# A change to a kernel

A Trainium2 kernel in raw Bass. Each change is traced through the code before it is run; then its result is given, and at the end why.

## The inputs

From the reference program:

~~~python
kernel_name = 'mk_flamingo_gated_d2_seqx_r4_1fc200'
~~~

The reference program's inputs, by name, type and shape:

~~~text
x: float32 [32, 256, 256]
ctx_2048: float32 [32, 120, 512]
mask_BxS2_if0: int32 [32, 120]
g_xattn: float32 [2]
g_ffn: float32 [2]
L0_xattn_w_qkv: float32 [768, 256]
L0_xattn_w_proj: float32 [256, 256]
L0_xattn_b_proj: float32 [256]
L0_ffn_weight: float32 [256, 256]
L0_ffn_bias: float32 [256]
L1_xattn_W_in: float32 [256, 256]
L1_xattn_b_in: float32 [256]
L1_xattn_g_res: float32 [256]
L1_xattn_g_init: float32 [512]
L1_ffn_rhs: float32 [256, 256]
~~~

## The kernel

This version passes the check below. Parts that the changes do not touch are left out, as marked.

~~~python
import math
from contextlib import ExitStack
import concourse.bass as bass
from concourse import mybir
F32 = mybir.dt.float32
BF16 = mybir.dt.bfloat16
I32 = mybir.dt.int32
ALU = mybir.AluOpType
ACT = mybir.ActivationFunctionType
AX = mybir.AxisListType
def flamingo_two_layers(
    nc: bass.Bass,
# ... lines 13 to 28 left out
):
    NB, S, C = x.shape
    NP, CC = ctx_2048.shape[1:]
    P = 128
    T = S // P
    KT = C // P
    H = 16
    D = C // H
    HU = H // 2
    KEYS = S + NP
    KEYP = 3 * P
    NKT = KEYP // P
    FC = S + KEYS
    SLOTS = 6
    KR = SLOTS * D
    KM = KR + 3
    VW = 32
    HG = 4
    NG = H // HG
    HS = NG * NKT * 2
    SR = 3
# ... lines 50 to 54 left out
    ROUND = 1.5 * 2.0 ** 23
    FAR = 16.0
    DT = -math.log(-math.expm1(-0.001))
    BCOEF = math.exp(-0.001)
# ... lines 59 to 62 left out
    plug_dram = nc.dram_tensor("plugs", (NB, S), F32, kind="Internal").ap()
    input_dram = nc.dram_tensor("recurrence_input", (NB, NP, C), F32, kind="Internal").ap()
    x_rows = x.rearrange("b (t p) c -> b p t c", p=P)
    out_rows = out.rearrange("b (t p) c -> b p t c", p=P)
    with ExitStack() as ctx:
        def sb(name, shape, dt=F32):
            return ctx.enter_context(nc.sbuf_tensor(name, shape, dt))
        def ps(name, shape, dt=F32):
            return ctx.enter_context(nc.psum_tensor(name, shape, dt))
        def sem(name):
            return ctx.enter_context(nc.semaphore(name))
        xs = sb("xs", [P, NB, T, C])
        ident = sb("ident", [P, P])
        identb = sb("identb", [P, P], BF16)
        ones = sb("ones", [P, P])
        onesb = sb("onesb", [P, P], BF16)
# ... lines 79 to 85 stand in the diff
        tg = sb("tg", [P, 4])
        wqkvT = sb("wqkvT", [P, KT, 3 * C])
        wprojT = sb("wprojT", [P, KT, C])
        winT = sb("winT", [P, KT, C])
        w0T = sb("w0T", [P, KT, C], BF16)
        w1q = sb("w1q", [P, KT, C], BF16)
        w1s = sb("w1s", [P, C])
        gres_c = sb("gres_c", [P, KT])
        bias_p = sb("bias_p", [P, C])
        bias_0 = sb("bias_0", [P, C])
        ginit = sb("ginit", [P, C])
        small = sb("small", [P, 24])
# ... lines 98 to 100 left out
        qk = sb("qk", [P, 2, FC])
        parts = sb("parts", [P, 2, 3, FC], BF16)
        q6 = sb("q6", [P, 4, HU, S], BF16)
        k6 = sb("k6", [P, 4, HU, KEYP], BF16)
        v = sb("v", [P, 2, NKT, H, VW])
        probs = sb("probs", [P, PR, 2 * S])
        cx = sb("cx", [P, 2, CC])
# ... lines 108 to 114 left out
        attn = sb("attn", [P, T, C])
# ... lines 116 to 123 left out
        lens_i = sb("lens_i", [NB, NP], I32)
        lens = sb("lens", [NB, NP])
        ends = sb("ends", [NB, NP])
        endsT = sb("endsT", [P, NB])
        plug = sb("plug", [P, 2, S])
        iota_n = sb("iota_n", [P, 1])
        sel = sb("sel", [P, 2 * NB], BF16)
# ... lines 131 to 133 left out
        st_ps = [ps(f"st_ps{i}", [P, 512]) for i in range(SR)]
        ms_ps = [ps(f"ms_ps{i}", [P, 512]) for i in range(2)]
        pv_ps = ps("pv_ps", [P, 512])
        misc = ps("misc", [P, 512])
        aux = ps("aux", [P, 512])
# ... lines 139 to 151 stand in the diff
        k6_ones = k6[KR:KM, :, :, :].rearrange("p r h k -> p (r h k)").bitcast(F32)
        KON = 4 * HU * KEYP // 2
        ONES_PAIR = 1.0 + 0x3F80 * 2.0 ** -23
        def again(lo, n, shape):
            return stage[:, lo:lo + n].rearrange(shape, t=T, c=C)
# ... lines 157 to 174 left out
        row1 = sb("row1", [1, 4])
        mv23 = sb("mv23", [P, 2, T, 2])
# ... lines 177 to 184 stand in the diff
        d_neg = [sem(f"d_neg{i}") for i in range(4)]
        d_dep = [sem(f"d_dep{i}") for i in range(2)]
# ... lines 187 to 189 left out
        s_hots = sem("s_hots")
        s_plugs = sem("s_plugs")
        s_dist = sem("s_dist")
# ... lines 193 to 199 stand in the diff
        s_nrm = sem("s_nrm")
        s_xn = sem("s_xn")
        s_xb = sem("s_xb")
        s_split = sem("s_split")
# ... lines 204 to 207 left out
        s_red = sem("s_red")
        s_negc = sem("s_negc")
        s_st = sem("s_st")
# ... lines 211 to 245 left out
        def wait(e, semaphore, value):
            if not isinstance(value, int) or value > 0:
                e.wait_ge(semaphore, value)
# ... lines 249 to 254 stand in the diff
            "xT": (0, 1, 1, 2), "q": (0, 2, 4, 2), "k": (0, 8, 4, 2), "proj": (0, 14, 4, -1), "v": (0, 20, 4, 1),
            "kcT": (1, 2, 1, 2), "o3": (1, 4, 1, -1), "aT": (1, 6, 1, -1), "neg1": (1, 8, 1, 0), "o0": (1, 9, 1, 0),
            "o1": (1, 16, 1, 0), "neg0": (1, 20, 1, 1), "o2": (1, 22, 1, 0),
        }
        AT = {
            "cxp": 0, "xnT": 0, "copy_o": 2, "kc": 4, "csq": 4, "q": 6, "aT": 6, "neg1": 8, "xn": 12, "k": 11, "decay": 12,
            "vcx": 14, "neg0": 20, "v": 23,
# ... lines 262 to 267 stand in the diff
            mine = [(u, off) for m, u, _, off in JOBS.values() if m == bank]
            if isinstance(b, int):
                n = sum(live(i + off) for i in range(FIRST, b) for _, off in mine)
                return n + sum(live(b + off) for u, off in mine if u < at)
# ... lines 272 to 274 left out
        def wait_taken(e, b, name):
            e.wait_ge(s_free[JOBS[name][0]], job_no(b, name) + 1)
# ... lines 277 to 284 left out
        def iterations(e, body, setup={}):
            for b in range(FIRST, LOOP0):
                body(b // 2, b % 2)
                if b in setup:
                    setup[b]()
            with e.Fori(LOOP0 // 2, LOOP1 // 2) as i:
                body(i, 0)
# ... lines 292 to 324 stand in the diff
                sp.dma_start(gres_c[:, k:k + 1], g_res[k * P:(k + 1) * P].rearrange("(p o) -> p o", o=1)).then_inc(d_w, 16)
            sp.dma_start(cx[0:NP, 1, :], ctx_2048[1]).then_inc(d_cx[1], 16)
            def stack(B, par, m):
                r = 2 * par + m
# ... lines 329 to 335 stand in the diff
                            sp.dma_start(q6[rows, r, :, :], parts[:, m, part, 0:S]).then_inc(d_stack[r], 16)
                        if K_PART[slot] == part:
                            sp.dma_start(k6[rows, r, :, 0:KEYS], parts[:, m, part, S:FC]).then_inc(d_stack[r], 16)
            def body(i, par):
                b, opp = i * 2 + par, 1 - par
                if live(b):
                    own_wait_taken(sp, b, "neg1")
                    sp.dma_start(q6[KR:KM, 2 * par + 1, :, :], negT[:, 1, :]).then_inc(d_neg[2 * par + 1], 16)
                if live(b + 5):
                    sp.wait_ge(s_stat0, (b + 4) * 4)
                    sp.dma_start(xs[:, b + 5, :, :], x_rows[b + 5]).then_inc(d_x[opp], 16)
# ... lines 347 to 352 stand in the diff
                    sp.wait_ge(d_plugs, 16)
                if live(b):
                    if live(b - 2):
                        sp.wait_ge(s_plug, b - 1)
                    sp.dma_start(plug[0:NP, par, :], plug_dram[b].partition_broadcast(NP)).then_inc(d_plug[par], 16)
# ... lines 358 to 372 left out
        def pool_attention(pool):
# ... lines 374 to 382 left out
            for c, value in enumerate((128.0 - ROUND, -ROUND, -128.0)):
                pool.memset(cst[:, c:c + 1], value).then_inc(s_const, 1)
            pool.memset(mv23[:, :, :, :], 1.0).then_inc(s_const, 1)
            pool.memset(gath[:, :, :], 1.0).then_inc(s_const, 1)
            pool.memset(mhalf[:, :], -0.5).then_inc(s_const, 1)
            pool.iota(iota_i[:, :], pattern=[[1, S]], base=0, channel_multiplier=0).then_inc(s_const, 1)
            pool.iota(iota_pi[:, :], pattern=[[0, 1]], base=0, channel_multiplier=1).then_inc(s_const, 1)
# ... lines 390 to 407 stand in the diff
                own_wait(pool, s_red, (B * H + (m + 1) * HU) * T)
                if live(B - 1):
                    own_wait_full(pool, b - 1, "neg1" if m else "neg0")
                pool.tensor_scalar(negp[:, m, :, 0, :], f, 1.0, 0.0, ALU.mult, ALU.add).then_inc(s_negc, 1)
                own_wait(pool, s_negc, c + 1)
                pool.tensor_tensor(f, f, negp[:, m, :, 0, :], ALU.subtract).then_inc(s_negc, 1)
                own_wait(pool, s_negc, c + 2)
                pool.tensor_scalar(negp[:, m, :, 1, :], f, 1.0, 0.0, ALU.mult, ALU.add).then_inc(s_negc, 1)
                own_wait(pool, s_negc, c + 3)
# ... lines 417 to 423 stand in the diff
                if live(b + 1):
                    own_wait(pool, d_stack[2 * opp + m], (i + (par + 1) // 2) * STACK + STACK)
                pool.tensor_scalar(parts[:, m, 0, :], f, 1.0, 0.0, ALU.mult, ALU.add).then_inc(s_split, 1)
                own_wait(pool, s_split, c + 1)
                pool.tensor_tensor(f, f, parts[:, m, 0, :], ALU.subtract).then_inc(s_split, 1)
                own_wait(pool, s_split, c + 2)
# ... lines 430 to 432 left out
            def body(i, par):
# ... lines 434 to 460 left out
                    split(b, 0, i, par, opp)
# ... lines 462 to 467 stand in the diff
                    split_neg(b + 1, 0, b)
# ... lines 469 to 475 stand in the diff
                    pool.tensor_copy(mv1[:, bass.ds((b - 1) * T, T), :], mvt[:, :, :]).then_inc(s_std, 1)
# ... lines 477 to 517 stand in the diff
                    g, k, pair = u // (2 * NKT), u // 2 % NKT, u % 2
                    r = 2 * par + 2 * u // HS
                    if u % (HS // 2) == 0:
                        pe.wait_ge(d_neg[r], i * 16 + 16)
                    wait(pe, s_exp, b * HS + u - SR + 1)
                    for j in range(2):
                        h = (g * HG + pair * 2 + j) % HU
                        mm = pe.matmul(st_ps[u % SR][:, j * S:(j + 1) * S], k6[0:KM, r, h, k * P:(k + 1) * P],
# ... lines 526 to 549 left out
                def make(name, part, off):
                    bank, _, parts_of, _ = JOBS[name]
# ... lines 552 to 554 left out
                    if name == "xT":
                        pe.wait_ge(s_xn, (b + 3) * 2)
                        for t in range(T):
                            for k in range(KT):
                                mm = pe.transpose(misc[:, k * S + t * P:k * S + (t + 1) * P],
                                                  xn[:, par, t, k * P:(k + 1) * P], ident[:, :])
                    elif name in ("q", "k"):
# ... lines 562 to 568 stand in the diff
                    elif name == "v":
                        mm = pe.matmul(misc[:, x0 * C:(x0 + 1) * C], xnT[:, opp, x1, x0 * P:(x0 + 1) * P],
                                       wqkvT[:, x1, 2 * C:3 * C], start=(x1 == 0), stop=(x1 == KT - 1), skip_group_check=True)
                    elif name == "proj":
                        if part == 0:
                            wait_taken(pe, b, "aT")
                        mm = pe.matmul(misc[:, x0 * C:(x0 + 1) * C], attnT[:, x1, x0 * P:(x0 + 1) * P],
                                       wprojT[:, x1, :], start=(x1 == 0), stop=(x1 == KT - 1), skip_group_check=True)
                    elif name == "kcT":
                        pe.wait_ge(s_cxp, b + 3)
                        for m in range(2):
                            mm = pe.transpose(aux[:, m * P:m * P + NP], cxp[0:NP, m * P:(m + 1) * P], ident[0:NP, 0:NP])
# ... lines 581 to 605 left out
                for u in range(HS):
# ... lines 607 to 610 left out
                    for name, (_, at, n, off) in JOBS.items():
                        if at <= u < at + n and live(b + off):
                            make(name, u - at, off)
# ... lines 614 to 616 left out
                    elif u % (2 * NKT) == 1 and u > 1 and live(b):
# ... lines 618 to 638 stand in the diff
                    for a in range(4):
# ... lines 640 to 694 stand in the diff
                    m = h // HU
                    if h % HU == 0 and t == 0 and live(B - 1):
                        dve.wait_ge(s_negc, ((B - 1) * 2 + m) * 4 + 4)
                    dve.wait_ge(s_ms, (B * H + h) * T + t + 1)
                    dve.tensor_reduce(neg[:, m, t, h % HU:h % HU + 1], ms_ps[t][:, 0:KEYS], AX.X, ALU.max,
                                      negate=True).then_inc(s_red, 1)
# ... lines 701 to 714 left out
                for u in range(HS):
# ... lines 716 to 750 left out
                    if isinstance(b, int) and b == LAST and u == HS - 1:
                        dve.tensor_reduce(mx1[:, bass.ds((b - 1) * T, T)], xs[:, b - 1, :, :], AX.X, ALU.max).then_inc(s_x1, 1)
                        dve.tensor_reduce(mn1[:, bass.ds((b - 1) * T, T)], xs[:, b - 1, :, :], AX.X, ALU.min).then_inc(s_x1, 1)
                    if u == AT["gath"] and live(b):
                        dve.wait_ge(s_dist, b + 1)
                        if live(b - 2):
# ... lines 757 to 780 stand in the diff
                    act.wait_ge(s_st, b * HS + u + 1)
                    wait(act, s_pv, b * (HS // 2) + (u - PR) // 2 + 1)
                    act.activation(probs[:, u % PR, :], st_ps[u % SR][:, :], ACT.Exp).then_inc(s_exp, 1)
# ... lines 784 to 793 left out
                for u in range(HS):
                    if u == AT["cxp"] and live(b + 2):
# ... lines 796 to 798 left out
                        for m in range(2):
                            ins = act.copy(cxp[0:NP, m * P:(m + 1) * P].rearrange("p (d h) -> p d h", h=HU),
                                           cx[0:NP, par, m * P:(m + 1) * P].rearrange("p (h d) -> p d h", d=D))
                        ins.then_inc(s_cxp, 1)
                    if u == AT["xnT"] and live(b + 2):
                        wait_full(act, b, "xT")
                        act.copy(xnT[:, par, :, :], misc[:, :].rearrange("p (k r) -> p k r", r=S)).then_inc(s_free[0], 1)
# ... lines 806 to 808 left out
                        copy_o(b, (u - AT["copy_o"]) // 6 - 1)
# ... lines 810 to 816 stand in the diff
                        if live(b):
                            act.wait_ge(s_u, b * 4 + 1)
                        act.activation(cjunk[0:NP, :], cx[0:NP, opp, :], ACT.Square, accum_out=csq[0:NP, 0:1]).then_inc(s_csq, 1)
                    if u == AT["q"] and live(b + 2):
                        wait_full(act, b, "q")
                        act.mul(qk[:, :, 0:S], misc[:, :].rearrange("p (m r) -> p m r", m=2), SCALE).then_inc(s_free[0], 1)
# ... lines 823 to 844 left out
                    if u == AT["vcx"] and live(b + 1):
# ... lines 846 to 848 left out
                        act.copy(v[0:NP, opp, T, :, 0:D], cx[0:NP, opp, C:CC].rearrange("p (h d) -> p h d", d=D)).then_inc(s_vcx, 1)
                    if u == AT["neg0"] and live(b + 1):
                        neg_rows(b + 1, i + (par + 1) // 2, opp, 0)
                    if u == AT["v"] and live(b + 1):
                        wait_full(act, b, "v")
                        act.wait_ge(s_vcx, b + 2)
# ... lines 855 to 861 stand in the diff
        def row_iterations(e, body):
            for n in range(ROW_PEEL):
                body(n // 2, n % 2)
            with e.Fori(ROW_PEEL // 2, NB // 2) as i:
                body(i, 0)
# ... lines 867 to 872 left out
        def sync_rows(sp):
            for q in d_dep + d_pow:
                sp.wait_ge(q, NB // 2 * 16)
            def body(i, par):
# ... lines 877 to 890 left out
        def pool_rows(pool):
# ... lines 892 to 924 left out
            row_iterations(pool, body)
        def tensor_rows(pe):
            pe.wait_ge(s_glob, 5)
            pe.transpose(misc[0:1, 0:P], am1[:, 0:1], ident[:, :]).then_inc(s_glob, 1)
# ... lines 929 to 934 stand in the diff
                    for t in range(T):
                        for k in range(KT):
                            mm = pe.transpose(bank[:, k * S + t * P:k * S + (t + 1) * P], rows[:, t, k * P:(k + 1) * P], identity[:, :])
                    mm.then_inc(done, 1)
                def product(bank, rowsT, w, done):
                    for t in range(T):
                        for k in range(KT):
                            mm = pe.matmul(bank[:, t * C:(t + 1) * C], rowsT[:, k, t * P:(t + 1) * P], w[:, k, :],
# ... lines 943 to 959 left out
                if live(n - MM1):
# ... lines 961 to 964 left out
                    for t in range(T):
# ... lines 966 to 968 left out
                        mm = pe.matmul(m1_ps[q][:, t * C:(t + 1) * C], gath[0:NP + 1, q, t * P:(t + 1) * P],
# ... lines 970 to 977 left out
                if live(n - MM2):
# ... lines 979 to 981 left out
                    product(m2_ps[q], q3T, w1q, r_m2)
            row_iterations(pe, body)
# ... lines 984 to 989 stand in the diff
            dve.scalar_tensor_tensor(am2[:, :], mn1[:, :], -1.0, nm1[:, :], ALU.mult, ALU.subtract).then_inc(s_glob, 1)
# ... lines 991 to 1148 left out
~~~

## The check

Each version is built for the chip and then run in the instruction-level simulator with its race detector on. The run must end, and the outputs must be finite and agree with the reference within bounds. A version can fail by a data race, a semaphore race, a deadlock, NaN or inf, wrong values, a read of memory that it has not written, or a refusal by the build. The simulator fills memory that was never written with NaN and refuses most reads of bytes that still belong to an earlier tile.

## Change 1, to the kernel above

~~~diff
--- before.py
+++ after.py
@@ -79,7 +79,7 @@
         ones2 = sb("ones2", [P, S])
         mhalf = sb("mhalf", [P, NB * T])
         iota_i = sb("iota_i", [P, S], I32)
-        iota_s = sb("iota_s", [P, S])
+        iota_s = sb("iota_s", [P, S], BF16)
         iota_pi = sb("iota_pi", [P, 1], I32)
         iota_p = sb("iota_p", [P, 1])
         gates = sb("gates", [P, 4])
@@ -139,13 +139,16 @@
         stage = probs[:, :, :].rearrange("p r c -> p (r c)")
         st_qkv = stage[:, 0:6 * C].rearrange("p (o c) -> p o c", c=C)
         st_proj = stage[:, 6 * C:8 * C].rearrange("p (o c) -> p o c", c=C)
-        st_in = stage[:, 8 * C:10 * C].rearrange("p (o c) -> p o c", c=C)
-        st_w0 = stage[:, 10 * C:12 * C].rearrange("p (o c) -> p o c", c=C)
-        st_w1 = stage[:, 12 * C:14 * C].rearrange("p (o c) -> p o c", c=C)
-        st_tmp = stage[:, 14 * C:16 * C].rearrange("p (o c) -> p o c", c=C)
-        st_b = attn[:, :, :].bitcast(BF16).rearrange("p t c -> p (t c)")
-        w0b = st_b[:, 0:2 * C].rearrange("p (o c) -> p o c", c=C)
-        w1b = st_b[:, 2 * C:4 * C].rearrange("p (o c) -> p o c", c=C)
+        q_stage = q6[:, 0:2, :, :].rearrange("p r h c -> p (r h c)").bitcast(F32)
+        k_stage = k6[:, 0:2, :, :].rearrange("p r h c -> p (r h c)").bitcast(F32)
+        st_w1 = q_stage[:, 0:2 * C].rearrange("p (o c) -> p o c", c=C)
+        st_w0 = q_stage[:, 2 * C:4 * C].rearrange("p (o c) -> p o c", c=C)
+        st_in = q_stage[:, 4 * C:6 * C].rearrange("p (o c) -> p o c", c=C)
+        st_tmp = q_stage[:, 6 * C:8 * C].rearrange("p (o c) -> p o c", c=C)
+        st_q = k_stage[:, 0:2 * C].rearrange("p (o c) -> p o c", c=C)
+        st_gt = k_stage[:, 2 * C:4 * C].rearrange("p (o c) -> p o c", c=C)
+        w0b = k_stage[:, 4 * C:5 * C].bitcast(BF16).rearrange("p (o c) -> p o c", c=C)
+        w1b = k_stage[:, 5 * C:6 * C].bitcast(BF16).rearrange("p (o c) -> p o c", c=C)
         hots = xs[:, NB - NB // 4:NB, :, :].rearrange("p b t c -> p (b t c)").bitcast(BF16).rearrange("p (b r) -> p b r", r=S)
         steps = xs[0:NB, NB - NB // 4 - 2, :, :]
         plugs = xs[0:NB, NB - NB // 4 - 1, 0, :]
@@ -177,8 +180,20 @@
         rn23 = sb("rn23", [P, 4, 2, T])
         am3 = sb("am3", [P, 2, T])
         ls3 = sb("ls3", [P, 2, T])
-        d_w0 = sem("d_w0")
+        d_qkv = sem("d_qkv")
+        d_gate = sem("d_gate")
+        d_bias = sem("d_bias")
+        d_proj = sem("d_proj")
         d_w = sem("d_w")
+        d_row = sem("d_row")
+        s_wqkv = sem("s_wqkv")
+        s_bias = sem("s_bias")
+        s_ends = sem("s_ends")
+        s_wproj = sem("s_wproj")
+        s_split0 = sem("s_split0")
+        s_bound = sem("s_bound")
+        s_row_pe = sem("s_row_pe")
+        s_row = sem("s_row")
         d_x = [sem(f"d_x{i}") for i in range(2)]
         d_cx = [sem(f"d_cx{i}") for i in range(2)]
         d_stack = [sem(f"d_stack{i}") for i in range(4)]
@@ -193,7 +208,6 @@
         s_const = sem("s_const")
         s_k6 = sem("s_k6")
         s_set_pe = sem("s_set_pe")
-        s_set_v = sem("s_set_v")
         s_set_a = sem("s_set_a")
         s_stat0 = sem("s_stat0")
         s_rn0 = sem("s_rn0")
@@ -249,6 +263,8 @@
         def own_wait(e, semaphore, value):
             e.wait_ge(semaphore, value)
             e.sem_inc(s_waits)
+        def splits(B, m):
+            return 0 if isinstance(B, int) and B * 2 + m == 0 else (B * 2 + m - 1) * 4
         def live(b):
             return not isinstance(b, int) or 0 <= b < NB
         JOBS = {
@@ -262,6 +278,8 @@
             "stats0": 1, "aggr0": 2, "norm": 4, "update": 18, "stats1": 19, "aggr1": 23, "mx": 8, "mn": 7, "gath": 21,
         }
         FIRST, LAST = -3, NB
+        HOTS = 4
+        HOT0 = HS - 1 - NB // HOTS
         LOOP0, LOOP1 = 2, NB - 6
         def job_no(b, name):
             bank, at = JOBS[name][:2]
@@ -292,33 +310,33 @@
                 body(i, 1)
             for b in range(LOOP1, LAST + 1):
                 body(b // 2, b % 2)
+        N_IDENT = 4
+        N_IOTA = 17
+        N_SEL = 20
+        N_V = 22
         N_CONST = 24
-        N_EARLY = 17
-        N_W0 = 6
-        N_W = 9
+        N_W = 5
+        N_ROW = 3
+        ROW_DONE = 17
         STACK = 2 * SLOTS * 16
         block = ctx.enter_context(nc.Block())
         def sync_attention(sp):
-            sp.dma_start(st_qkv, w_qkv.rearrange("(o p) c -> p o c", p=P)).then_inc(d_w0, 16)
-            sp.dma_start(xs[:, 0, :, :], x_rows[0]).then_inc(d_x[0], 16)
+            sp.dma_start(st_qkv, w_qkv.rearrange("(o p) c -> p o c", p=P)).then_inc(d_qkv, 16)
+            for dst, src in ((gates[:, 0:2], g_xattn.partition_broadcast(P)), (gates[:, 2:4], g_ffn.partition_broadcast(P))):
+                sp.dma_start(dst, src).then_inc(d_gate, 16)
+            sp.dma_start(cx[0:NP, 0, :], ctx_2048[0]).then_inc(d_cx[0], 16)
+            sp.dma_start(xs[:, 1, :, :], x_rows[1]).then_inc(d_x[1], 16)
             for dst, src in (
-                (gates[:, 0:2], g_xattn.partition_broadcast(P)),
-                (gates[:, 2:4], g_ffn.partition_broadcast(P)),
                 (bias_p[:, :], b_proj.partition_broadcast(P)),
                 (bias_0[:, :], b_ternary.partition_broadcast(P)),
                 (ginit[:, :], g_init[0:C].partition_broadcast(P)),
             ):
-                sp.dma_start(dst, src).then_inc(d_w0, 16)
-            sp.dma_start(cx[0:NP, 0, :], ctx_2048[0]).then_inc(d_cx[0], 16)
-            sp.dma_start(xs[:, 1, :, :], x_rows[1]).then_inc(d_x[1], 16)
+                sp.dma_start(dst, src).then_inc(d_bias, 16)
+            sp.dma_start(st_proj, w_proj.rearrange("(o p) c -> p o c", p=P)).then_inc(d_proj, 16)
             for dst, src in (
-                (st_w1, w_int8.rearrange("(o p) c -> p o c", p=P)),
-                (st_w0, w_ternary.rearrange("(o p) c -> p o c", p=P)),
-                (st_proj, w_proj.rearrange("(o p) c -> p o c", p=P)),
-                (st_in, w_in.rearrange("(o p) c -> p o c", p=P)),
+                (lens_i[:, :], patch_lens),
                 (u_in[NP:NP + 1, 0, :], b_in.rearrange("(o c) -> o c", o=1)),
                 (u_in[NP:NP + 1, 1, :], b_in.rearrange("(o c) -> o c", o=1)),
-                (lens_i[:, :], patch_lens),
             ):
                 sp.dma_start(dst, src).then_inc(d_w, 16)
             for k in range(KT):
@@ -329,7 +347,10 @@
                 U = B * 2 + m
                 wait(sp, s_st, (U - 3) * (HS // 2))
                 for part, steps in ((0, 1), (1, 3), (2, 4)):
-                    sp.wait_ge(s_split, U * 4 + steps)
+                    if isinstance(B, int) and B == 0 and m == 1:
+                        sp.wait_ge(s_split0, steps)
+                    else:
+                        sp.wait_ge(s_split, splits(B, m) + steps)
                     for slot in range(SLOTS):
                         rows = slice(slot * D, slot * D + D)
                         if Q_PART[slot] == part:
@@ -347,6 +368,10 @@
                 if live(b + 1):
                     own_wait(sp, s_u, (b + 1) * 4 + 4)
                     sp.dma_start(input_dram[b + 1], u_in[0:NP, opp, :]).then_inc(d_dep[opp], 16)
+                if isinstance(b, int) and b == NB - 1:
+                    sp.wait_ge(s_st, (NB - 1) * HS)
+                    for dst, src in ((st_in, w_in), (st_w1, w_int8), (st_w0, w_ternary)):
+                        sp.dma_start(dst, src.rearrange("(o p) c -> p o c", p=P)).then_inc(d_row, 16)
                 if isinstance(b, int) and b == 0:
                     sp.wait_ge(s_plugs, 3)
                     sp.dma_start(plug_dram, plugs).then_inc(d_plugs, 16)
@@ -390,18 +415,17 @@
             pool.wait_ge(s_const, 15)
             pool.tensor_copy(iota_s[:, :], iota_i[:, :]).then_inc(s_const, 1)
             pool.tensor_copy(iota_p[:, :], iota_pi[:, :]).then_inc(s_const, 1)
-            pool.memset(k6[0:KR, :, :, KEYS:KEYP], 0.0).then_inc(s_const, 1)
-            pool.wait_ge(s_const, 18)
-            pool.memset(k6_ones[:, KON // 2:], ONES_PAIR).then_inc(s_const, 1)
-            pool.wait_ge(s_const, 19)
-            pool.memset(v[:, :, :, :, D:VW], 0.0).then_inc(s_const, 1)
-            pool.wait_ge(s_const, 20)
-            pool.memset(v[:, :, :, :, D:D + 1], 1.0).then_inc(s_const, 1)
             pool.tensor_scalar(iota_n[:, :], iota_p[:, :], -1.0, 0.0, ALU.mult, ALU.add).then_inc(s_const, 1)
             pool.memset(sel[:, :], 0.0).then_inc(s_const, 1)
-            pool.wait_ge(s_const, 23)
+            pool.wait_ge(s_const, 19)
             pool.memset(sel[:, NB:NB + 1], 1.0).then_inc(s_const, 1)
-            pool.wait_ge(s_set_v, 3)
+            def values_pad():
+                pool.memset(v[:, :, :, :, D:VW], 0.0).then_inc(s_const, 1)
+                pool.wait_ge(s_const, 21)
+                pool.memset(v[:, :, :, :, D:D + 1], 1.0).then_inc(s_const, 1)
+            def keys_pad():
+                pool.memset(k6[0:KR, :, :, KEYS:KEYP], 0.0).then_inc(s_const, 1)
+                pool.memset(k6_ones[:, KON // 2:], ONES_PAIR).then_inc(s_const, 1)
             def split_neg(B, m, b):
                 f = neg[:, m, :, :]
                 c = (B * 2 + m) * 4
@@ -417,7 +441,7 @@
                 pool.tensor_tensor(negp[:, m, :, 2, :], f, negp[:, m, :, 1, :], ALU.subtract).then_inc(s_negc, 1)
             def split(b, m, i, par, opp):
                 f = qk[:, m, :]
-                c = (b + 2) * 8 + m * 4
+                c = splits(b + 2, m)
                 own_wait_taken(pool, b, "q")
                 own_wait_taken(pool, b, "kcT")
                 own_wait_taken(pool, b, "k")
@@ -462,6 +486,8 @@
                 if live(b + 3):
                     B = b + 3
                     pool.wait_ge(s_xn, B * 2 + 2)
+                    if isinstance(b, int) and B == 0:
+                        pool.wait_ge(s_bias, 3)
                     for t in range(T):
                         pool.tensor_tensor(xs[:, B, t, :], xs[:, B, t, :], bias_p[:, :], ALU.add).then_inc(s_xb, 1)
                 if live(b + 1):
@@ -469,7 +495,7 @@
                 if live(b):
                     own_wait(pool, d_plug[par], i * 16 + 16)
                     pool.tensor_scalar(plug[0:NP, par, :], plug[0:NP, par, :], 0.0, iota_n[0:NP, :], ALU.add, ALU.add).then_inc(s_dist, 1)
-                if live(b + 2):
+                if live(b + 2) and live(b + 1):
                     split(b, 1, i, par, opp)
                 if live(b - 1):
                     own_wait(pool, s_x1, (b - 1) * 6 + 4)
@@ -477,41 +503,48 @@
                     pool.tensor_scalar(rs[:, :], mvt[:, :, 1], 1.0, LN_EPS, ALU.mult, ALU.add).then_inc(s_std, 1)
                     own_wait(pool, s_std, (b - 1) * 3 + 2)
                     pool.tensor_tensor(rs1[:, bass.ds((b - 1) * T, T)], rs[:, :], mhalf[:, 0:T], ALU.pow).then_inc(s_std, 1)
-            iterations(pool, body)
+            iterations(pool, body, {-3: values_pad, -2: keys_pad})
         def tensor_attention(pe):
-            pe.wait_ge(s_const, N_EARLY)
-            pe.wait_ge(d_w0, N_W0 * 16)
+            pe.wait_ge(s_const, N_IDENT)
+            pe.wait_ge(d_qkv, 16)
             for k in range(KT):
                 for o in range(3 * C // P):
                     bank, at = (st_ps[k], o) if o < 4 else (st_ps[2], k * 2 + o - 4)
                     mm = pe.transpose(bank[:, at * P:(at + 1) * P], st_qkv[:, o, k * P:(k + 1) * P], ident[:, :])
             mm.then_inc(s_set_pe, 1)
             def setup():
-                pe.wait_ge(d_w, N_W * 16)
-                for bank, src in ((ms_ps[0], st_proj), (ms_ps[1], st_in), (pv_ps, st_w1)):
-                    for k in range(KT):
+                pe.wait_ge(d_proj, 16)
+                for k in range(KT):
+                    for o in range(C // P):
+                        mm = pe.transpose(pv_ps[:, k * C + o * P:k * C + (o + 1) * P], st_proj[:, o, k * P:(k + 1) * P], ident[:, :])
+                mm.then_inc(s_set_pe, 1)
+                pe.wait_ge(s_ends, 4)
+                pe.transpose(st_ps[0][0:NP, 0:NB], ends[:, :], ident[0:NB, 0:NB]).then_inc(s_set_pe, 1)
+            def row_weights(u):
+                if u == 7:
+                    pe.wait_ge(d_row, N_ROW * 16)
+                    pe.wait_ge(s_red, NB * H * T)
+                    for bank, src in ((ms_ps[0], st_in), (ms_ps[1], st_w1)):
+                        for k in range(KT):
+                            for o in range(C // P):
+                                mm = pe.transpose(bank[:, k * C + o * P:k * C + (o + 1) * P], src[:, o, k * P:(k + 1) * P], ident[:, :])
+                        mm.then_inc(s_row_pe, 1)
+                if u == 11:
+                    pe.wait_ge(s_row, 2)
+                    pe.matmul(ms_ps[0][:, 0:1], ones[:, :], small[:, 0:1], start=True, stop=True).then_inc(s_row_pe, 1)
+                if u == 16:
+                    pe.wait_ge(s_row, 9)
+                    for o in range(C // P):
+                        mm = pe.matmul(ms_ps[0][:, C + o * P:C + (o + 1) * P], ones[:, :], st_tmp[:, o, 0:P], start=True, stop=True)
+                    mm.then_inc(s_row_pe, 1)
+                if u == 22:
+                    pe.wait_ge(s_row, 15)
+                    for half_, wb in ((0, w0b), (1, w1b)):
                         for o in range(C // P):
-                            mm = pe.transpose(bank[:, k * C + o * P:k * C + (o + 1) * P], src[:, o, k * P:(k + 1) * P], ident[:, :])
-                    mm.then_inc(s_set_pe, 1)
-                pe.wait_ge(s_set_v, 8)
-                pe.transpose(st_ps[0][0:NP, 0:NB], ends[:, :], ident[0:NB, 0:NB]).then_inc(s_set_pe, 1)
-                pe.wait_ge(s_set_v, 12)
-                pe.matmul(st_ps[1][:, 0:1], ones[:, :], small[:, 0:1], start=True, stop=True).then_inc(s_set_pe, 1)
-                pe.wait_ge(s_set_v, 19)
-                for o in range(C // P):
-                    mm = pe.matmul(ms_ps[0][:, o * P:(o + 1) * P], ones[:, :], st_tmp[:, o, 0:P], start=True, stop=True)
-                mm.then_inc(s_set_pe, 1)
-                pe.wait_ge(s_set_v, 25)
-                for o in range(C // P):
-                    for k in range(KT):
-                        pe.transpose(pv_ps[:, :].bitcast(BF16)[:, k * C + o * P:k * C + (o + 1) * P],
-                                     w0b[:, o, k * P:(k + 1) * P], identb[:, :])
-                        mm = pe.transpose(ms_ps[1][:, :].bitcast(BF16)[:, k * C + o * P:k * C + (o + 1) * P],
-                                          w1b[:, o, k * P:(k + 1) * P], identb[:, :])
-                mm.then_inc(s_set_pe, 1)
-                pe.wait_ge(s_set_v, 27)
-                pe.wait_ge(s_k6, 1)
-                pe.wait_ge(s_const, N_CONST)
+                            for k in range(KT):
+                                at = half_ * KT * C + k * C + o * P
+                                mm = pe.transpose(ms_ps[1][:, :].bitcast(BF16)[:, at:at + P], wb[:, o, k * P:(k + 1) * P], identb[:, :])
+                    mm.then_inc(s_row_pe, 1)
             def body(i, par):
                 b, opp = i * 2 + par, 1 - par
                 def scores_t(u):
@@ -562,7 +595,7 @@
                         if name == "q" and part == 0:
                             wait_taken(pe, b, "xT")
                             if not live(b + 1):
-                                pe.wait_ge(s_set_v, 4)
+                                pe.wait_ge(s_wqkv, 1)
                         at = (name == "k") * C + x0 * P
                         mm = pe.matmul(misc[:, x0 * S:(x0 + 1) * S], wqkvT[:, x1, at:at + P], xnT[:, par, x1, :],
                                        start=(x1 == 0), stop=(x1 == KT - 1), skip_group_check=True)
@@ -618,21 +651,24 @@
                         for k in range(NKT):
                             attend(b, par, (u // (2 * NKT) - 1) * NKT + k)
                     all_scores(others)
-            def boundaries():
-                pe.wait_ge(s_hots, NB)
-                for j in range(NB):
-                    mm = pe.matmul(pv_ps[0:NB, 0:S], sel[0:NP, NB - j:2 * NB - j], hots[0:NP, j, :],
-                                   start=(j == 0), stop=(j == NB - 1))
-                mm.then_inc(s_set_pe, 1)
-            iterations(pe, body, {-2: setup, -1: boundaries})
+                    if isinstance(b, int) and b == -1 and u >= HOT0 + 1:
+                        if u == HOT0 + 1:
+                            pe.wait_ge(s_wproj, 1)
+                            pe.wait_ge(s_const, N_SEL)
+                        pe.wait_ge(s_hots, (u - HOT0) * HOTS)
+                        for j in range((u - HOT0 - 1) * HOTS, (u - HOT0) * HOTS):
+                            mm = pe.matmul(pv_ps[0:NB, 0:S], sel[0:NP, NB - j:2 * NB - j], hots[0:NP, j, :],
+                                           start=(j == 0), stop=(j == NB - 1), skip_group_check=True)
+                        if u == HS - 1:
+                            mm.then_inc(s_bound, 1)
+                    if isinstance(b, int) and b == NB - 1:
+                        row_weights(u)
+            def padded():
+                pe.wait_ge(s_k6, 1)
+                pe.wait_ge(s_const, N_CONST)
+            iterations(pe, body, {-2: setup, -1: padded})
         def vector_attention(dve):
             dve.memset(k6_ones[:, 0:KON // 2], ONES_PAIR).then_inc(s_k6, 1)
-            dve.wait_ge(d_w0, N_W0 * 16)
-            dve.wait_ge(s_const, N_EARLY)
-            dve.wait_ge(s_set_a, 1)
-            for vec, gate in ((bias_p, 0), (bias_0, 2)):
-                dve.tensor_scalar(vec[:, :], vec[:, :], tg[:, gate:gate + 1], None, ALU.mult).then_inc(s_set_v, 1)
-            dve.tensor_scalar(ginit[:, :], ginit[:, :], BCOEF, None, ALU.mult).then_inc(s_set_v, 1)
             def weights_qkv():
                 dve.wait_ge(s_set_pe, 1)
                 for k in range(KT):
@@ -640,55 +676,98 @@
                         dve.tensor_copy(wqkvT[:, k, a * P:(a + 1) * P].rearrange("p (d h) -> p d h", h=HU),
                                         st_ps[k][:, a * P:(a + 1) * P].rearrange("p (h d) -> p d h", d=D))
                     ins = dve.tensor_copy(wqkvT[:, k, 2 * C:], st_ps[2][:, k * C:(k + 1) * C])
-                ins.then_inc(s_set_v, 1)
+                ins.then_inc(s_wqkv, 1)
+                dve.wait_ge(s_set_a, 1)
+                dve.wait_ge(d_bias, 3 * 16)
+                for vec, gate in ((bias_p, 0), (bias_0, 2)):
+                    dve.tensor_scalar(vec[:, :], vec[:, :], tg[:, gate:gate + 1], None, ALU.mult).then_inc(s_bias, 1)
+                dve.tensor_scalar(ginit[:, :], ginit[:, :], BCOEF, None, ALU.mult).then_inc(s_bias, 1)
             def setup():
                 dve.wait_ge(d_w, N_W * 16)
-                dve.tensor_copy(lens[:, :], lens_i[:, :]).then_inc(s_set_v, 1)
-                dve.wait_ge(s_set_v, 5)
-                dve.tensor_tensor_scan(ends[:, :], ones[0:NB, 0:NP], lens[:, :], -1.0, ALU.mult, ALU.add).then_inc(s_set_v, 1)
-                dve.wait_ge(s_set_v, 6)
-                dve.tensor_scalar(lens[:, :], ends[:, :], 0.0, float(S), ALU.is_lt, ALU.mult).then_inc(s_set_v, 1)
-                dve.wait_ge(s_set_v, 7)
-                dve.tensor_tensor(ends[:, :], ends[:, :], lens[:, :], ALU.add).then_inc(s_set_v, 1)
+                dve.wait_ge(s_const, N_IOTA)
+                dve.tensor_copy(lens[:, :], lens_i[:, :]).then_inc(s_ends, 1)
+                dve.wait_ge(s_ends, 1)
+                dve.tensor_tensor_scan(ends[:, :], ones[0:NB, 0:NP], lens[:, :], -1.0, ALU.mult, ALU.add).then_inc(s_ends, 1)
+                dve.wait_ge(s_ends, 2)
+                dve.tensor_scalar(lens[:, :], ends[:, :], 0.0, float(S), ALU.is_lt, ALU.mult).then_inc(s_ends, 1)
+                dve.wait_ge(s_ends, 3)
+                dve.tensor_tensor(ends[:, :], ends[:, :], lens[:, :], ALU.add).then_inc(s_ends, 1)
+                f = qk[:, 1, :]
+                for name in ("q", "kcT", "k"):
+                    wait_taken(dve, -2, name)
+                dve.tensor_scalar(parts[:, 1, 0, :], f, 1.0, 0.0, ALU.mult, ALU.add).then_inc(s_split0, 1)
+                dve.wait_ge(s_split0, 1)
+                dve.tensor_tensor(f, f, parts[:, 1, 0, :], ALU.subtract).then_inc(s_split0, 1)
+                dve.wait_ge(s_split0, 2)
+                dve.tensor_scalar(parts[:, 1, 1, :], f, 1.0, 0.0, ALU.mult, ALU.add).then_inc(s_split0, 1)
+                dve.wait_ge(s_split0, 3)
+                dve.tensor_tensor(parts[:, 1, 2, :], f, parts[:, 1, 1, :], ALU.subtract).then_inc(s_split0, 1)
+                dve.wait_ge(s_set_pe, 2)
+                dve.tensor_copy(wprojT[:, :, :], pv_ps[:, :].rearrange("p (k c) -> p k c", c=C)).then_inc(s_wproj, 1)
                 dve.wait_ge(s_set_pe, 3)
-                dve.tensor_copy(wprojT[:, :, :], ms_ps[0][:, :].rearrange("p (k c) -> p k c", c=C)).then_inc(s_set_v, 1)
-                for k in range(KT):
-                    ins = dve.tensor_scalar(winT[:, k, :], ms_ps[1][:, k * C:(k + 1) * C], gres_c[:, k:k + 1], None, ALU.mult)
-                ins.then_inc(s_set_v, 1)
-                dve.wait_ge(s_set_pe, 5)
-                dve.tensor_copy(endsT[0:NP, :], st_ps[0][0:NP, 0:NB]).then_inc(s_set_v, 1)
-                dve.tensor_reduce(small[:, 0:1], st_w0, AX.XY, ALU.add, apply_absolute_value=True).then_inc(s_set_v, 1)
-                dve.wait_ge(s_set_pe, 4)
-                w1t = pv_ps[:, :].rearrange("p (k c) -> p k c", c=C)
-                dve.tensor_reduce(small[:, 2:4], w1t, AX.X, ALU.max, apply_absolute_value=True).then_inc(s_set_v, 1)
-                dve.wait_ge(s_set_v, 13)
-                dve.tensor_scalar(small[:, 2:4], small[:, 2:4], 1e-12, 1.0 / 127.0, ALU.max, ALU.mult).then_inc(s_set_v, 1)
-                dve.wait_ge(s_set_v, 14)
-                dve.reciprocal(small[:, 4:6], small[:, 2:4]).then_inc(s_set_v, 1)
-                dve.wait_ge(s_set_pe, 6)
-                dve.tensor_scalar(small[:, 1:2], st_ps[1][:, 0:1], 1.0 / (C * C), None, ALU.mult).then_inc(s_set_v, 1)
-                dve.wait_ge(s_set_v, 16)
-                dve.tensor_scalar(small[:, 6:7], small[:, 1:2], 0.5, None, ALU.mult).then_inc(s_set_v, 1)
-                dve.tensor_scalar(small[:, 7:8], small[:, 1:2], -0.5, None, ALU.mult).then_inc(s_set_v, 1)
-                for o in range(C // P):
-                    ins = dve.tensor_scalar(st_tmp[:, o, 0:P], ident[:, :], small[:, 2 + o:3 + o], None, ALU.mult)
-                ins.then_inc(s_set_v, 1)
-                for o in range(C // P):
-                    ins = dve.tensor_scalar(st_in[:, o, :], w1t[:, o, :], small[:, 4 + o:5 + o], 127.0, ALU.mult, ALU.min)
-                ins.then_inc(s_set_v, 1)
-                dve.wait_ge(s_set_v, 20)
-                dve.tensor_scalar(st_in, st_in, -127.0, ROUND, ALU.max, ALU.add).then_inc(s_set_v, 1)
-                dve.wait_ge(s_set_v, 21)
-                dve.tensor_scalar(w1b, st_in, -ROUND, None, ALU.add).then_inc(s_set_v, 1)
-                dve.tensor_scalar(st_proj, st_w0, small[:, 6:7], None, ALU.is_gt).then_inc(s_set_v, 1)
-                dve.tensor_scalar(st_w0, st_w0, small[:, 7:8], None, ALU.is_lt).then_inc(s_set_v, 1)
-                dve.wait_ge(s_set_v, 24)
-                dve.tensor_tensor(w0b, st_proj, st_w0, ALU.subtract).then_inc(s_set_v, 1)
-                dve.wait_ge(s_set_pe, 7)
-                dve.tensor_scalar(w1s[:, :], ms_ps[0][:, 0:C], tg[:, 3:4], None, ALU.mult).then_inc(s_set_v, 1)
-                dve.wait_ge(s_set_pe, 8)
-                dve.tensor_copy(w0T[:, :, :], pv_ps[:, :].bitcast(BF16)[:, 0:KT * C].rearrange("p (k c) -> p k c", c=C))
-                dve.tensor_copy(w1q[:, :, :], ms_ps[1][:, :].bitcast(BF16)[:, 0:KT * C].rearrange("p (k c) -> p k c", c=C)).then_inc(s_set_v, 1)
+                dve.tensor_copy(endsT[0:NP, :], st_ps[0][0:NP, 0:NB]).then_inc(s_ends, 1)
+                dve.wait_ge(s_ends, 5)
+            def boundaries(u):
+                if u == 0:
+                    dve.wait_ge(s_bound, 1)
+                    dve.tensor_scalar(steps[:, 0, :], pv_ps[0:NB, 0:S], 1.0, None, ALU.min).then_inc(s_plugs, 1)
+                if u == 1:
+                    dve.wait_ge(s_plugs, 1)
+                    dve.tensor_tensor_scan(steps[:, 1, :], ones2[0:NB, :], steps[:, 0, :], -1.0, ALU.mult, ALU.add).then_inc(s_plugs, 1)
+                if u == 2:
+                    dve.wait_ge(s_plugs, 2)
+                    dve.tensor_scalar(plugs, steps[:, 1, :], 0.0, float(NP - 1), ALU.max, ALU.min).then_inc(s_plugs, 1)
+            w1t = ms_ps[1][:, :].rearrange("p (k c) -> p k c", c=C)
+            def row_weights(u):
+                if u == 9:
+                    dve.wait_ge(s_row_pe, 1)
+                    for k in range(KT):
+                        ins = dve.tensor_scalar(winT[:, k, :], ms_ps[0][:, k * C:(k + 1) * C], gres_c[:, k:k + 1], None, ALU.mult)
+                    ins.then_inc(s_row, 1)
+                if u == 10:
+                    dve.tensor_reduce(small[:, 0:1], st_w0, AX.XY, ALU.add, apply_absolute_value=True).then_inc(s_row, 1)
+                if u == 11:
+                    dve.wait_ge(s_row_pe, 2)
+                    dve.tensor_reduce(small[:, 2:4], w1t, AX.X, ALU.max, apply_absolute_value=True).then_inc(s_row, 1)
+                if u == 12:
+                    dve.wait_ge(s_row, 3)
+                    dve.tensor_scalar(small[:, 2:4], small[:, 2:4], 1e-12, 1.0 / 127.0, ALU.max, ALU.mult).then_inc(s_row, 1)
+                    dve.wait_ge(s_row, 4)
+                    dve.reciprocal(small[:, 4:6], small[:, 2:4]).then_inc(s_row, 1)
+                    dve.wait_ge(s_row_pe, 3)
+                    dve.tensor_scalar(small[:, 1:2], ms_ps[0][:, 0:1], 1.0 / (C * C), None, ALU.mult).then_inc(s_row, 1)
+                    dve.wait_ge(s_row, 6)
+                    dve.tensor_scalar(small[:, 6:7], small[:, 1:2], 0.5, None, ALU.mult).then_inc(s_row, 1)
+                    dve.tensor_scalar(small[:, 7:8], small[:, 1:2], -0.5, None, ALU.mult).then_inc(s_row, 1)
+                if u == 13:
+                    for o in range(C // P):
+                        ins = dve.tensor_scalar(st_tmp[:, o, 0:P], ident[:, :], small[:, 2 + o:3 + o], None, ALU.mult)
+                    ins.then_inc(s_row, 1)
+                if u == 14:
+                    for o in range(C // P):
+                        ins = dve.tensor_scalar(st_q[:, o, :], w1t[:, o, :], small[:, 4 + o:5 + o], 127.0, ALU.mult, ALU.min)
+                    ins.then_inc(s_row, 1)
+                if u == 15:
+                    dve.wait_ge(s_row, 10)
+                    dve.tensor_scalar(st_q, st_q, -127.0, ROUND, ALU.max, ALU.add).then_inc(s_row, 1)
+                if u == 16:
+                    dve.wait_ge(s_row, 11)
+                    dve.tensor_scalar(w1b, st_q, -ROUND, None, ALU.add).then_inc(s_row, 1)
+                if u == 17:
+                    dve.tensor_scalar(st_gt, st_w0, small[:, 6:7], None, ALU.is_gt).then_inc(s_row, 1)
+                if u == 18:
+                    dve.tensor_scalar(st_w0, st_w0, small[:, 7:8], None, ALU.is_lt).then_inc(s_row, 1)
+                if u == 19:
+                    dve.wait_ge(s_row, 14)
+                    dve.tensor_tensor(w0b, st_gt, st_w0, ALU.subtract).then_inc(s_row, 1)
+                if u == 20:
+                    dve.wait_ge(s_row_pe, 4)
+                    dve.tensor_scalar(w1s[:, :], ms_ps[0][:, C:2 * C], tg[:, 3:4], None, ALU.mult).then_inc(s_row, 1)
+                if u == HS - 1:
+                    dve.wait_ge(s_row_pe, 5)
+                    w01 = ms_ps[1][:, :].bitcast(BF16)
+                    dve.tensor_copy(w0T[:, :, :], w01[:, 0:KT * C].rearrange("p (k c) -> p k c", c=C))
+                    dve.tensor_copy(w1q[:, :, :], w01[:, KT * C:2 * KT * C].rearrange("p (k c) -> p k c", c=C)).then_inc(s_row, 1)
             def body(i, par):
                 b, opp = i * 2 + par, 1 - par
                 def maximum(B, h, t):
@@ -757,24 +836,22 @@
                             dve.wait_ge(d_pow[par], (i - 1) * 16 + 16)
                         dve.scalar_tensor_tensor(gath[0:NP, par, :], plug[0:NP, par, :], -FAR, plug[0:NP, par, :],
                                                  ALU.mult, ALU.max).then_inc(s_plug, 1)
-                    if isinstance(b, int) and b == -1 and u < NB // 2:
-                        for j in range(2 * u, 2 * u + 2):
+                    if isinstance(b, int) and b == -1 and HOT0 <= u < HS - 1:
+                        for j in range((u - HOT0) * HOTS, (u - HOT0 + 1) * HOTS):
                             dve.tensor_scalar(hots[0:NP, j, :], iota_s[0:NP, :], endsT[0:NP, j:j + 1], None,
                                               ALU.is_equal).then_inc(s_hots, 1)
+                    if isinstance(b, int) and b == 0 and u < 3:
+                        boundaries(u)
+                    if isinstance(b, int) and b == NB - 1:
+                        row_weights(u)
                     maxima(others)
-            def boundaries():
-                dve.wait_ge(s_set_pe, 9)
-                dve.tensor_scalar(steps[:, 0, :], pv_ps[0:NB, 0:S], 1.0, None, ALU.min).then_inc(s_plugs, 1)
-                dve.wait_ge(s_plugs, 1)
-                dve.tensor_tensor_scan(steps[:, 1, :], ones2[0:NB, :], steps[:, 0, :], -1.0, ALU.mult, ALU.add).then_inc(s_plugs, 1)
-                dve.wait_ge(s_plugs, 2)
-                dve.tensor_scalar(plugs, steps[:, 1, :], 0.0, float(NP - 1), ALU.max, ALU.min).then_inc(s_plugs, 1)
-            iterations(dve, body, {-3: weights_qkv, -2: setup, -1: boundaries})
+            iterations(dve, body, {-3: weights_qkv, -2: setup})
         def scalar_attention(act):
-            act.wait_ge(d_w0, N_W0 * 16)
+            act.dma_start(xs[:, 0, :, :], x_rows[0]).then_inc(d_x[0], 16)
+            act.wait_ge(d_gate, 2 * 16)
             act.activation(tg[:, :], gates[:, :], ACT.Tanh).then_inc(s_set_a, 1)
-            def setup():
-                act.wait_ge(s_set_v, 27)
+            def staged():
+                act.wait_ge(s_set_pe, 2)
             def body(i, par):
                 b, opp = i * 2 + par, 1 - par
                 def exp(u):
@@ -810,7 +887,9 @@
                     if u == AT["kc"] and live(b + 2):
                         wait_full(act, b, "kcT")
                         if live(b + 1):
-                            act.wait_ge(s_split, (b + 2) * 8)
+                            act.wait_ge(s_split, splits(b + 2, 0))
+                            if isinstance(b, int) and b == -1:
+                                act.wait_ge(s_split0, 4)
                         act.copy(qk[:, :, 2 * S:FC], aux[:, 0:2 * P].rearrange("p (m r) -> p m r", m=2)[:, :, 0:NP]).then_inc(s_free[1], 1)
                     if u == AT["csq"] and live(b + 1):
                         act.wait_ge(d_cx[opp], (i + (par + 1) // 2) * 16 + 16)
@@ -855,7 +934,7 @@
                         act.copy(v[:, opp, 0:T, :, 0:D], misc[:, :].rearrange("p (t h d) -> p t h d", t=T, d=D)).then_inc(s_free[0], 1)
                     if live(b):
                         exp(u)
-            iterations(act, body, {-2: setup})
+            iterations(act, body, {-1: staged})
         ROUND0, MM0, UPD0, NORM1, MM1, UPD1, NORM3, QUANT, MM2, SCALED, FINAL = 1, 2, 3, 4, 5, 6, 7, 8, 9, 10, 11
         ROW_PEEL = 12
         LOAD = 4
@@ -929,6 +1008,7 @@
             pe.wait_ge(s_glob, 7)
             pe.matmul(misc[:, P:P + 1], ones[0:1, :], row1[:, 0:1], start=True, stop=True).then_inc(s_glob, 1)
             pe.wait_ge(s_glob, 13)
+            pe.wait_ge(s_row, ROW_DONE)
             def body(i, par):
                 n = i * 2 + par
                 def transposes(bank, rows, identity, done):
@@ -984,6 +1064,7 @@
         def vector_rows(dve):
             dve.wait_ge(s_x1, NB * 6)
             dve.wait_ge(s_std, NB * 3)
+            dve.wait_ge(s_row, ROW_DONE)
             dve.tensor_scalar(nm1[:, :], mv1[:, :, 0], -1.0, None, ALU.mult).then_inc(s_glob, 1)
             dve.wait_ge(s_glob, 1)
             dve.tensor_tensor(am1[:, :], mx1[:, :], nm1[:, :], ALU.add).then_inc(s_glob, 1)
~~~

### Trace

1. The diff, hunk by hunk.
- `iota_s` becomes BF16.
- Row-weight staging moves from `stage` and `attn` to `q_stage`/`k_stage`, which are slots 0:2 of `q6`/`k6`.
- `d_w0` and `s_set_v` are removed; `d_qkv`, `d_gate`, `d_bias`, `d_proj`, `d_row`, `s_wqkv`, `s_bias`, `s_ends`, `s_wproj`, `s_split0`, `s_bound`, `s_row_pe` and `s_row` are new.
- `splits`, `HOTS` and `HOT0` are new, as are the constants `N_IDENT`, `N_IOTA`, `N_SEL`, `N_V`, `N_ROW` and `ROW_DONE`.
- sync: the loads are regrouped; three row-weight loads move into `body` at `b == NB - 1`; `stack` uses `s_split0`.
- pool: the pads move to setup slots -3 and -2; `split(b, 1)` is skipped at b=-2; `s_bias` is waited.
- PE: `setup` shrinks; `row_weights(u)` runs at b=NB-1 in `ms_ps`; the boundary matmuls run inside b=-1; `padded` follows -1.
- DVE: the matching split; `boundaries(u)` at b=0.
- ACT: it loads `xs[:, 0]`; `staged` follows -1.
- Row passes: waits for `s_row` at 17.

2. Sizes. `xT` fills `misc` with KT*S columns and `st_ps` holds 2*S, which fits S=C=256, T=KT=2, H=16, D=16, HU=8, NKT=3. HS = 4*3*2 = 24. `q_stage` has 2*8*256 bf16 = 2048 fp32 = 8C, and `st_tmp` ends at 8C. `k_stage` has 2*8*384 bf16 = 3072 fp32 = 12C, and `w1b` ends at 6C. C/2 fp32 per C bf16 makes `4*C:5*C` hold 2C bf16, as needed. All fit. SBUF growth is negative.

3. Is `iota_s` in BF16 exact? The values are 0 to 255, and bf16 holds all integers to 256. `endsT` stays fp32, and the Trainium skill says a [P,1] scalar is read at its own dtype. Exact.

4. First split. Pool skips m=1 at b=-2 because `live(b + 1)` is false there. DVE writes the same parts with `s_split0` 1, 2, 3, 4, and each dependent read follows a wait of 1, 2 or 3. `splits(0,0)`=0, `splits(0,1)` is replaced by `s_split0`, `splits(1,0)`=4 and `splits(1,1)`=8. Pool has issued 4 increments for B=0, so B=1 begins at 4. ACT's `kc` at b=-1 waits 4 and `s_split0` 4. Consistent.

5. Set-up on PSUM. `st_proj` goes to `pv_ps` after `d_proj`; DVE copies it to `wprojT` and raises `s_wproj`. The boundary matmuls wait `s_wproj` before writing `pv_ps`. `ends` goes to `st_ps[0]` after `s_ends` 4, which DVE reaches only after `weights_qkv` has read `st_ps[0]`. Closed. ACT writes `probs` only after `staged`, `s_set_pe` 2, which covers both staging transposes.

6. Are `boundaries(0)` on DVE at b=0 and the first `attend` of b=0 on `pv_ps` ordered? `attend` is issued from u=7 (`u % (2 * NKT) == 1 and u > 1`). Its waits and those of `all_scores` are left out, so this cannot be decided. It is carried as an open doubt only.

7. Constants. Pool increments before the pads: the wait at 15, then `iota_s`, `iota_p` reach 17 = `N_IOTA`; `iota_n`, `sel` reach 19; the `sel` one reaches 20 = `N_SEL`; `values_pad` 22; `keys_pad` 24 = `N_CONST`. `N_W` is 3 + KT = 5. `N_ROW` is 3.

8. `s_row` by hand. u=9:1, u=10:2, u=11:3, u=12: 4,5,6,7,8, u=13:9, u=14:10, u=15:11, u=16:12, u=17:13, u=18:14, u=19:15, u=20:16, u=23:17. The PE waits are 2 (u=11), 9 (u=16) and 15 (u=22). `w0b` is increment 15 and `w1b` is 12, so the last holds. `ROW_DONE` = 17 agrees. DVE waits `s_row_pe` 1 to 5, and PE raises two at u=7 and one each at 11, 16 and 22. Among themselves PE and DVE make no cycle.

9. Is slot 0:2 free when the row weights land? b=NB-1 is odd, so it uses r=2,3. SP waits `s_st` at (NB-1)*HS, the last transposed score of NB-2. The overwrite of the old operands is ordered.

10. When does SP issue these row loads? In SP's `body` at b=NB-1 the printed first lines are `if live(b): own_wait_taken(sp, b, "neg1")` and the `q6[KR:KM, 2 * par + 1, :, :]` DMA. The `live(b + 5)` and `live(b + 1)` blocks are dead at NB-1. Only then come `sp.wait_ge(s_st, (NB - 1) * HS)` and the three `d_row` loads. So the row loads sit behind the `neg1` wait on one in-order instruction stream.

11. What meets that `neg1` wait? `JOBS["neg1"]` is `(1, 8, 1, 0)`: bank 1, position 8, one part, offset 0. PE makes it with `if at <= u < at + n and live(b + off): make(...)`, hence at u=8 of body NB-1. `wait_taken` waits `s_free[1]` for `job_no(b, name) + 1`.
- Earlier bodies give kcT NB, o3 NB-2, aT NB-2, neg1 NB-1, o0 NB-1, neg0 NB, o1 NB-1, o2 NB-1: together 8NB-8.
- Body NB-1 adds o3 (u=4) and aT (u=6): 8NB-6. `kcT` is not live.
- The wait value is therefore 8NB-5, which needs `neg1` of body NB-1 itself taken.
With PE stopped before u=8, `s_free[1]` can be at most 8NB-6.

12. Where does PE stop? At the end of each trip of its `u` loop, after the jobs and `all_scores(others)`, PE runs `row_weights(u)` for `b == NB - 1`. At u=7 this is `pe.wait_ge(d_row, N_ROW * 16)`, that is 48. PE does not reach u=8 before `d_row` is 48.

13. Can another engine break the circle? `d_row` is incremented only by the three SP loads. The `neg1` bank copy in ACT has to follow PE's transpose, which is made at u=8. `own_wait_taken` has its definition left out, but its name and its pairing with `wait_taken` match the `own_wait` shown, a wait plus an increment of `s_waits`. The slot it guards confirms the meaning: the DMA reads `negT[:, 1, :]` of this same b, and `scores_t` waits `d_neg[r]` for r=2*par+1 from u=12 of this b. The job therefore cannot have been done in body NB-2.
The circle is: PE u=7 waits `d_row`; SP waits `neg1` taken; `neg1` needs PE u=8. It does not depend on timing.

14. Why do the earlier bodies not stop? For b<NB-1, `row_weights` is absent, so SP waiting until PE's u=8 is harmless. The wait `s_red >= NB * H * T` in the same u=7 block is a separate matter: all maxima precede `neg1` anyway.

15. Weighing. The counts, sizes and small-value arithmetic hold. The `pv_ps` order in step 6 remains only possible. The circle of steps 10 to 13 is met on every schedule in body NB-1, before any row pass. The forecast is a run that stops with PE on `d_row` and SP on `s_free[1]`.

Verdict before the run: it deadlocks (chance of passing: 4 in 100).

### Result

The version failed with a data race.

~~~text
RaceCondition: Single-core race (core 0)
READ(iota_p) without proper synchronization with prior op WRITE(iota_p) which is Pool instruction #22, but this READ is only synchronized with Pool instructions through #20.
Prior Instruction I-888 :  PL TensorCopy out=[dt.float32@iota_p_set:[[1, 128], [1, 1]]] in=[dt.int32@iota_pi_set:[[1, 128], [1, 1]]]  update:S[s_const]++1
Current Instruction I-889 :  PL TensorScalarPtr out=[dt.float32@iota_n_set:[[1, 128], [1, 1]]] in=[dt.float32@iota_p_set:[[1, 128], [1, 1]], -1, 0] op0=AluOpType.mult reverse0=False op1=AluOpType.add reverse1=False apply_transpose=False is_tensor_scalar_addr=False is_scalar_tensor_tensor=False is_tensor_tensor_scan=False negate_second_output=False  update:S[s_const]++1
~~~

## Trying a fix

The message's write is Pool instruction 22, `iota_p`; its reader, the `iota_n` line, has Pool completions only through 20. Before the change, `wait_ge(s_const, 18)` and later waits stood between them for the pads. Moving the pads into `values_pad` and `keys_pad` removed those waits. The wait at 15 covers only the iotas; `iota_s` and `iota_p` make 16 and 17. The reader needs 17, on Pool itself. The later wait at 19 covers `iota_n` and `sel`.

Steps 10 to 13 of the trace name a second fault that this stop would hide: PE at u=7 waits for `d_row`, whose loads stand behind SP's `neg1` wait, which needs PE's u=8. The loads have to precede that wait. They need only `s_st`, so moving them keeps PE's schedule.

~~~diff
--- before.py
+++ after.py
@@ -360,4 +360,8 @@
             def body(i, par):
                 b, opp = i * 2 + par, 1 - par
+                if isinstance(b, int) and b == NB - 1:
+                    sp.wait_ge(s_st, (NB - 1) * HS)
+                    for dst, src in ((st_in, w_in), (st_w1, w_int8), (st_w0, w_ternary)):
+                        sp.dma_start(dst, src.rearrange("(o p) c -> p o c", p=P)).then_inc(d_row, 16)
                 if live(b):
                     own_wait_taken(sp, b, "neg1")
@@ -369,8 +373,4 @@
                     own_wait(sp, s_u, (b + 1) * 4 + 4)
                     sp.dma_start(input_dram[b + 1], u_in[0:NP, opp, :]).then_inc(d_dep[opp], 16)
-                if isinstance(b, int) and b == NB - 1:
-                    sp.wait_ge(s_st, (NB - 1) * HS)
-                    for dst, src in ((st_in, w_in), (st_w1, w_int8), (st_w0, w_ternary)):
-                        sp.dma_start(dst, src.rearrange("(o p) c -> p o c", p=P)).then_inc(d_row, 16)
                 if isinstance(b, int) and b == 0:
                     sp.wait_ge(s_plugs, 3)
@@ -416,4 +416,5 @@
             pool.tensor_copy(iota_s[:, :], iota_i[:, :]).then_inc(s_const, 1)
             pool.tensor_copy(iota_p[:, :], iota_pi[:, :]).then_inc(s_const, 1)
+            pool.wait_ge(s_const, 17)
             pool.tensor_scalar(iota_n[:, :], iota_p[:, :], -1.0, 0.0, ALU.mult, ALU.add).then_inc(s_const, 1)
             pool.memset(sel[:, :], 0.0).then_inc(s_const, 1)
~~~

The wait at 17 orders the `iota_p` write before its read and changes no count. The loads now wait only for the scores of NB-2, which need nothing from SP's body NB-1, so the circle opens, and the slots they overwrite are idle because NB-1 uses slots 2 and 3. A wait lost with `s_set_v` or `N_EARLY` in a left-out line, or the `pv_ps` order of step 6, may still fail the run. Chance of passing: 68 in 100.

The patched version failed with a data race.

~~~text
RaceCondition: Serialization hazard (Pool instruction with Q7 core 6 writing SBUF partitions 96-111 then Pool instruction with Q7 core 0 writing SBUF partitions 96-111): the earlier instruction is Pool instruction #41 and engine Pool is only synchronized with Pool instructions through #38 when the current instruction issues; two Q7 cores both reading, or both writing, the same 16 SBUF partitions at the same time can corrupt data and hang the Pool engine (seen on trn2 hardware). Make the Pool engine wait for the earlier instruction's completion before it issues the current one.
Earlier instruction:
I-934 :  PL TensorTensor out=[dt.float32@xs_set+768:[[16384, 128], [1, 256]]] in=[dt.float32@xs_set+768:[[16384, 128], [1, 256]], dt.float32@bias_p_set:[[256, 128], [1, 256]]] op=AluOpType.add  update:S[s_xb]++1
Current instruction:
[cut]
~~~

### A second try, on top of the first

The run gets past the `iota_p` race, so that fault is gone and one it hid shows; the moved loads are not yet reached. The earlier instruction, Pool 41, is the `bias_p` add at `xs_set+768`, batch 1 and t=1, in body -2; Pool is synchronized with itself only through 38. The current one is cut, but `keys_pad` follows that body, and its `k6_ones` memset starts at partition `KR` = 96, so its core 0 meets core 6 of the add. Change 1 moved it there, out of the waits at 18 and 19. The adds have raised `s_xb` T times for each of two batches, so the wait is for 2 * T. The same hazard lies behind the memset: body -1's full-partition work could meet it, so `s_const` at 24 is awaited too.

~~~diff
--- before.py
+++ after.py
@@ -427,5 +427,7 @@
             def keys_pad():
                 pool.memset(k6[0:KR, :, :, KEYS:KEYP], 0.0).then_inc(s_const, 1)
+                pool.wait_ge(s_xb, 2 * T)
                 pool.memset(k6_ones[:, KON // 2:], ONES_PAIR).then_inc(s_const, 1)
+                pool.wait_ge(s_const, N_CONST)
             def split_neg(B, m, b):
                 f = neg[:, m, :, :]
~~~

Both sides of the `k6_ones` memset are now ordered on Pool, and the `k6` pad memset before it covers only partitions 0 to 95. Both waits count increments Pool has already issued, so they add no circle and no count changes. What stays open is later in the run: the `pv_ps` order of step 6, left-out readers that relied on the removed waits, and the row weights in body NB-1. Chance of passing: 70 in 100.

The patched version passed the check.

The run confirms that no reported race, hazard or stop remains; it was not run on a chip. It does not show that the `d_row` circle would have stopped a run, nor test the wait at 24 alone. The patch cures both reported faults and keeps the change. The wait at 24 and the move of the three row loads answer no message that was shown. In the first cause, "covers only the iotas" is false: the wait at 15 also covers the earlier constants.

## Why change 1 failed

First fault: the rule comes from the first message. In the check, Pool program order alone does not order a read after a write; a completion has to be awaited. The pads' waits did this before the change.

Second fault: a Pool instruction's Q7 cores are counted from its operand's start partition. A memset that starts at 96 therefore puts core 0 on partitions that core 6 serves in an instruction that starts at 0. Two cores both reading or both writing the same 16 partitions at one time are a hazard on trn2, even where the two tensors differ. The message's current instruction is cut. The printed order and the partitions point to the `k6_ones` memset, and the run with a wait placed just before it passed. `pool.wait_ge(s_const, 18)` before the `k6_ones` memset and `pool.wait_ge(s_const, 19)` after it kept its neighbours apart.

On a chip. For `iota_p` the harm is unclear. Both instructions start at partition 0 and cover 128 partitions, so each core reads what it wrote itself, while the warning in the Trainium skill's "GPSIMD Engine Reference" is about partitions that a different core wrote. The second hazard is real on trn2. Neither was run on a chip.

The trace in hindsight. Step 7 stopped short. Its counts are right, but it checked only that totals matched `N_IOTA`, `N_SEL` and `N_CONST`, and totals do not show that accesses are ordered. It never asked what `iota_n` reads, nor which partitions the moved `k6_ones` memset starts at or what now runs beside it. The diff prints the removed waits at 18 and 19, the `iota_n` line and the moved `k6_ones` memset, enough to see either fault before any run.

The circle of steps 10 to 13 recounts correctly: 8NB-6 available against 8NB-5 needed, with PE held at u=7 on `d_row`. It is likely a real fault, but no run showed it, and it rests on a reading of `own_wait_taken`, whose definition is left out. Both reported faults lie far ahead of body NB-1, so step 15 ranked wrongly. The patched version does not have the circle: it issues the three `d_row` loads before `own_wait_taken(sp, b, "neg1")`.

To carry over. When a block with its semaphore waits is moved out of a straight run of Pool instructions, recheck each access, moved or left in place, against the last wait before it, and check the moved instructions' start partitions against their new neighbours. Matching final counts do not show that a wait stands between a write and its read.
